# A change to a kernel

A Trainium2 kernel in raw Bass. Each change is traced through the code before it is run; then its result is given, and at the end why.

## The inputs

From the reference program:

~~~python
kernel_name = 'mk_prb_d4_jaxref_r8_4963f0'
~~~

The reference program's inputs, by name, type and shape:

~~~text
L0_attn_hidden_states: float32 [2, 2048, 128]
L0_attn_in_proj_w: float32 [128, 512]
L0_attn_conv_w: float32 [256, 4]
L0_attn_conv_b: float32 [256]
L0_attn_x_proj_w: float32 [256, 96]
L0_attn_dt_proj_w: float32 [64, 256]
L0_attn_dt_proj_b: float32 [256]
L0_attn_dt_ln_w: float32 [64]
L0_attn_b_ln_w: float32 [16]
L0_attn_c_ln_w: float32 [16]
L0_attn_A_log: float32 [256, 16]
L0_attn_D_skip: float32 [256]
L0_attn_out_proj_w: float32 [256, 128]
L0_attn_input_ln_w: float32 [128]
L0_attn_pre_moe_ln_w: float32 [128]
L0_attn_gate_w: float32 [128, 512]
L0_attn_up_w: float32 [128, 512]
L0_attn_down_w: float32 [512, 128]
L0_ffn_gate_w: float32 [32, 128]
L0_ffn_expert_gate: float32 [32, 64, 128]
L0_ffn_expert_up: float32 [32, 64, 128]
L0_ffn_expert_down: float32 [32, 128, 64]
L0_ffn_shared_gate_w: float32 [64, 128]
L0_ffn_shared_up_w: float32 [64, 128]
L0_ffn_shared_down_w: float32 [128, 64]
L1_attn_attention_mask: int32 [4, 512]
L1_attn_Wk: float32 [128, 128]
L1_attn_bk: float32 [128]
L1_attn_Wka: float32 [128, 128]
L1_attn_bka: float32 [128]
L1_attn_Wv: float32 [128, 128]
L1_attn_bv: float32 [128]
L1_attn_gamma: float32 [128]
L1_attn_beta: float32 [128]
L1_ffn_router_w: float32 [128, 4]
L1_ffn_router_b: float32 [4]
L1_ffn_load_balancer: float32 [4]
L1_ffn_sw_w1: float32 [128, 512]
L1_ffn_sw_w3: float32 [128, 512]
L1_ffn_sw_w2: float32 [512, 128]
L1_ffn_me_eq_w: float32 [128, 128]
L1_ffn_me_eq_b: float32 [128]
L1_ffn_me_wv: float32 [128, 128]
L1_ffn_me_bv: float32 [128]
L1_ffn_me_wo: float32 [128, 128]
L1_ffn_me_bo: float32 [128]
L1_ffn_me_c1w: float32 [128, 256]
L1_ffn_me_c1b: float32 [256]
L1_ffn_me_c2w: float32 [256, 128]
L1_ffn_me_c2b: float32 [128]
L1_ffn_ce_syn_w: float32 [128, 128]
L1_ffn_ce_syn_b: float32 [128]
L1_ffn_ce_wv: float32 [128, 128]
L1_ffn_ce_bv: float32 [128]
L1_ffn_ce_wo: float32 [128, 128]
L1_ffn_ce_bo: float32 [128]
L1_ffn_ce_n1g: float32 [128]
L1_ffn_ce_n1b: float32 [128]
L1_ffn_ce_f1w: float32 [128, 256]
L1_ffn_ce_f1b: float32 [256]
L1_ffn_ce_f2w: float32 [256, 128]
L1_ffn_ce_f2b: float32 [128]
L1_ffn_ce_n2g: float32 [128]
L1_ffn_ce_n2b: float32 [128]
L1_ffn_ce_gen_w: float32 [128, 128]
L1_ffn_ce_gen_b: float32 [128]
L1_ffn_ml_w1: float32 [128, 512]
L1_ffn_ml_b1: float32 [512]
L1_ffn_ml_w2: float32 [512, 128]
L1_ffn_ml_b2: float32 [128]
L2_attn_qkv_w: float32 [384, 128]
L2_attn_proj_w: float32 [128, 128]
L2_attn_proj_b: float32 [128]
L2_attn_curvature: float32 [1, 4, 1, 1]
L2_ffn_weight: float32 [128, 128]
L3_attn_Wq: float32 [128, 128]
L3_attn_bq: float32 [128]
L3_attn_Wk: float32 [128, 128]
L3_attn_bk: float32 [128]
L3_attn_Wv: float32 [128, 128]
L3_attn_bv: float32 [128]
L3_attn_Wo: float32 [128, 128]
L3_attn_bo: float32 [128]
L3_ffn_Wq: float32 [128, 512]
L3_ffn_Wkv: float32 [128, 1024]
L3_ffn_Ws: float32 [128, 8]
L3_ffn_Wo: float32 [8, 64, 128]
L3_ffn_bo: float32 [8, 128]
~~~

## The kernel

This version passes the check below. Parts that the changes do not touch are left out, as marked.

~~~python
from contextlib import ExitStack, contextmanager
import numpy as np
import concourse.bass as bass
from concourse import mybir
F32 = mybir.dt.float32
BF16 = mybir.dt.bfloat16
ALU = mybir.AluOpType
ACT = mybir.ActivationFunctionType
AX = mybir.AxisListType
B, S, D = 2, 2048, 128
T = B * S
CH = 512
NC = T // CH
CPB = S // CH
NT = T // 128
# ... lines 16 to 19 left out
        self.at, n = {}, 0
# ... lines 21 to 70 left out
    def sb(self, name, shape, dt=F32):
        return self.stack.enter_context(self.nc.sbuf_tensor(f"{self.name}_{name}", shape, dt))
    def ps(self, name, shape, dt=F32):
        return self.stack.enter_context(self.nc.psum_tensor(f"{self.name}_{name}", shape, dt))
# ... lines 75 to 77 left out
def wait(eng, sem, value, alone=None):
    eng.wait_ge(sem, value)
    if alone is not None:
        eng.sem_inc(alone, 1)
# ... lines 82 to 111 left out
        ps = sc.ps("ps", [128, NC * CH])
# ... lines 113 to 157 left out
        ps = sc.ps("ps", [128, NC * CH])
        ready, act_done, dve_done = sc.sem("ready"), sc.sem("act_done"), sc.sem("dve_done")
        counts = {"act": 0, "dve": 0}
        before = []
# ... lines 162 to 213 left out
def expert_blocks(nc, name, src, blocks, weights, dst, resid, bias=None):
    nb = len(blocks)
    m = [b["gate"].shape[1] for b in blocks]
    twice = [b.get("up") is not None and b.get("sel") is not None for b in blocks]
    with Scope(nc, name) as sc:
# ... lines 219 to 224 left out
        with nc.Block() as block:
            @block.tensor
            def _(pe):
# ... lines 228 to 233 left out
                with pe.Fori(0, NC) as c:
                    for j, blk in enumerate(blocks):
                        if j >= 2:
                            wait(pe, hid_done, c * nb + (j - 1), pe_waits if m[j] < 128 else None)
                        pe.matmul(g_ps[0:m[j], j % 2, :], blk["gate"], cols(src, c), start=True, stop=True).then_inc(gate_ready, 1)
                        if blk.get("up") is not None:
                            last = pe.matmul(u_ps[0:m[j], j % 2, :], blk["up"], cols(src, c), start=True, stop=True)
                        if blk.get("sel") is not None:
                            last = pe.matmul(w_ps[0:m[j], j % 2, :], blk["sel"], cols(weights, c), start=True, stop=True)
                        last.then_inc(factors_ready, 1)
# ... lines 244 to 247 left out
            def _(act):
                with act.Fori(0, NC) as c:
                    for j, blk in enumerate(blocks):
                        wait(act, gate_ready, c * nb + (j + 1))
                        if j >= 2:
                            wait(act, hid_done, c * nb + (j - 1))
# ... lines 254 to 256 left out
            def _(dve):
                dve.sem_inc(out_free, 1)
                steps = Steps(dve, own)
                with steps.loop(NC, sum(twice) + (bias is not None)) as c:
                    for j, blk in enumerate(blocks):
                        wait(dve, act_done, c * nb + (j + 1))
                        wait(dve, factors_ready, c * nb + (j + 1))
                        if j >= 2:
                            wait(dve, down_done, c * nb + (j - 1))
# ... lines 266 to 271 left out
                    wait(dve, down_done, c * nb + nb)
# ... lines 273 to 303 left out
def split3(nc, name, src, dst, rows, part):
    with Scope(nc, name) as sc:
        hi, r1, mid = sc.sb("hi", [rows, T], BF16), sc.sb("r1", [rows, T]), sc.sb("mid", [rows, T], BF16)
# ... lines 307 to 318 left out
def softplus(nc, pre, tmp):
    with Scope(nc, "softplus") as sc:
        own, ln_done, dve_done = sc.sem("act_step"), sc.sem("ln_done"), sc.sem("dve_done")
        with nc.Block() as block:
# ... lines 323 to 334 left out
            def _(dve):
                for h in range(2):
                    for b in range(B):
                        wait(dve, ln_done, h * B + b + 1)
                        p, t = pre[:, h, b * S:(b + 1) * S], tmp[:, b * S:(b + 1) * S]
                        dve.scalar_tensor_tensor(out=p, in0=p, scalar=0.0, in1=t, op0=ALU.max, op1=ALU.add).then_inc(dve_done, 1)
def selective_scan(nc, dt, xs, zs, bc, bc_sel, A, D_skip, ident):
    NSEG = S // SEG
    with Scope(nc, "scan") as sc:
# ... lines 344 to 357 left out
        with nc.Block() as block:
            @block.tensor
            def _(pe):
# ... lines 361 to 371 left out
                def add_up(g, n, first, last):
                    for k in range(2):
                        wait(pe, hc_ready, u(g, n, k) + 3)
                        if first:
                            wait(pe, y_taken, g * 2 + (k + 1))
                        for q in range(SEG // CH):
                            mm = pe.matmul(y_ps[:, k, q * CH:(q + 1) * CH], ident, hC[:, k, q * CH:(q + 1) * CH],
                                           start=first, stop=last)
                        mm.then_inc(hc_used, 1)
# ... lines 381 to 412 left out
            def _(dve):
                dve.sem_inc(b_used, 1)
                dve.sem_inc(c_copied, 1)
                for credit in (scanned, hc_ready, hc_used, y_taken):
                    dve.sem_inc(credit, 2)
# ... lines 418 to 506 left out
def router_logits(pe, ps, src, w, n, biases=None, ones=None):
    for t in range(NT):
        out = ps[:, t * n:(t + 1) * n]
        last = not biases
        mm = pe.matmul(out, src[:, t * 128:(t + 1) * 128], w, start=True, stop=last)
# ... lines 512 to 524 left out
def spread_weights(nc, name, w, e, wT, ident_b):
    with Scope(nc, name) as sc:
        parts = sc.sb("parts", [128, NT, 3 * e], BF16)
        rest = sc.sb("rest", [128, NT, e])
        ps = sc.ps("ps", [128, T], BF16)
        own, parts_done, turned, copied = sc.sem("dve_step"), sc.sem("parts_done"), sc.sem("turned"), sc.sem("copied")
        per = 8
        with nc.Block() as block:
            @block.vector
            def _(dve):
                steps = Steps(dve, own)
                hi, mid, low = (parts[:, :, q * e:(q + 1) * e] for q in range(3))
# ... lines 537 to 539 left out
                dve.tensor_tensor(low, rest[:, :, :], mid, ALU.subtract).then_inc(parts_done, 1)
# ... lines 541 to 551 left out
def route_groups(nc, src, router, tri, w):
    groups, kept, k = 8, 4, 8
    with Scope(nc, "route0") as sc:
# ... lines 555 to 558 left out
        ps = sc.ps("ps", [128, NT * NE0])
        own, logits_ready, scored = sc.sem("dve_step"), sc.sem("logits_ready"), sc.sem("scored")
        maxed = sc.sem("maxed")
        with nc.Block() as block:
# ... lines 563 to 570 left out
            def _(dve):
# ... lines 572 to 589 left out
                dve.tensor_tensor(w, w, total[:, :, :].to_broadcast([128, NT, NE0]), ALU.mult).then_inc(maxed, 1)
# ... lines 591 to 623 left out
def route_softmax(nc, src, router, biases, ones_row, tri, w):
    with Scope(nc, "route1") as sc:
# ... lines 626 to 628 left out
        ps = sc.ps("ps", [128, NT * NE1])
        own, logits_ready, shifted, exped = sc.sem("dve_step"), sc.sem("logits_ready"), sc.sem("shifted"), sc.sem("exped")
        with nc.Block() as block:
# ... lines 632 to 639 left out
            def _(dve):
# ... lines 641 to 645 left out
                dve.tensor_tensor(rank[:, :, :], logit[:, :, :], top[:, :, :].to_broadcast([128, NT, NE1]),
                                  ALU.subtract).then_inc(shifted, 1)
# ... lines 648 to 652 left out
def weighted_sum(nc, name, x, consts, product, wT):
    n = len(consts) + 1
    with Scope(nc, name) as sc:
# ... lines 656 to 660 left out
        with nc.Block() as block:
# ... lines 662 to 675 left out
            def _(dve):
                dve.sem_inc(done, 1)
# ... lines 678 to 698 left out
        ps = sc.ps("ps", [128, 8, CH])
# ... lines 700 to 746 left out
ST = S // 128
# ... lines 748 to 751 left out
        ps = sc.ps("ps", [128, NT * n])
# ... lines 753 to 766 left out
def head_inputs(nc, xn, W, cos, sin, jobs):
# ... lines 768 to 771 left out
    with Scope(nc, "hi") as sc:
# ... lines 773 to 775 left out
        rest, t_rest = sc.sb("rest", [128, 4, CH]), sc.sb("t_rest", [128, 4, CH])
# ... lines 777 to 786 left out
        with nc.Block() as block:
# ... lines 788 to 803 left out
            def _(act):
# ... lines 805 to 817 left out
                def highs(n):
                    act.wait_ge(scaled, n + 1)
                    act.activation(part(parts, n, 0), a[:, n % 4, :], ACT.Copy).then_inc(high, 1)
                    act.activation(part(t_parts, n, 0), time[:, n % 4, :], ACT.Copy).then_inc(t_high, 1)
                def mids(n):
                    act.wait_ge(rested, n + 1)
                    act.activation(part(parts, n, 1), rest[:, n % 4, :], ACT.Copy).then_inc(mid, 1)
# ... lines 825 to 829 left out
            def _(dve):
# ... lines 831 to 853 left out
                def rests(n):
                    dve.wait_ge(high, n + 1)
                    if n >= 4:
                        dve.wait_ge(low, n - 3)
                    dve.tensor_tensor(rest[:, n % 4, :], a[:, n % 4, :], part(parts, n, 0), ALU.subtract).then_inc(rested, 1)
                def lows(n):
                    dve.wait_ge(mid, n + 1)
                    dve.tensor_tensor(part(parts, n, 2), rest[:, n % 4, :], part(parts, n, 1), ALU.subtract).then_inc(low, 1)
# ... lines 862 to 864 left out
            def _(pool):
                def rests(n):
# ... lines 867 to 869 left out
                    pool.tensor_tensor(t_rest[:, n % 4, :], time[:, n % 4, :], part(t_parts, n, 0), ALU.subtract).then_inc(t_rested, 1)
                def lows(n):
                    pool.wait_ge(t_mid, n + 1)
                    pool.tensor_tensor(part(t_parts, n, 2), t_rest[:, n % 4, :], part(t_parts, n, 1), ALU.subtract).then_inc(t_low, 1)
# ... lines 874 to 886 left out
def store_rows(nc, name, m, n, dram, ident_b, negate):
    with Scope(nc, name) as sc:
        parts, rest = sc.sb("parts", [128, 3, n], BF16), sc.sb("rest", [128, n])
        turned_sb = sc.sb("turned", [128, 3, 2, 128], BF16)
        ps = sc.ps("ps", [128, 3, 2, 128], BF16)
        own, split, turned, copied, stored = (sc.sem(k) for k in ("dve_step", "split", "turned_", "copied", "stored"))
        pieces = [(o, min(128, n - o)) for o in range(0, n, 128)]
        with nc.Block() as block:
            @block.vector
            def _(dve):
# ... lines 897 to 902 left out
                dve.tensor_tensor(parts[:, 2, :], rest[:, :], parts[:, 1, :], ALU.subtract).then_inc(split, 1)
# ... lines 904 to 907 left out
            def _(pe):
                pe.wait_ge(split, 1)
# ... lines 910 to 922 left out
def load_stacks(sp, q_dst, k_dst, qd, kd, head, b, sem, rows=HD, at=0):
# ... lines 924 to 928 left out
def row_extremes(nc, name, loads, rows, heads, m, op, mask, ident_b):
    with Scope(nc, name) as sc:
        q, k = sc.sb("q", [64 + rows, 2, S], BF16), sc.sb("k", [64 + rows, 2, S], BF16)
        mt = sc.sb("mt", [128, 2, ST])
        ps = sc.ps("ps", [128, 2, S])
# ... lines 934 to 937 left out
        with nc.Block() as block:
# ... lines 939 to 947 left out
            def _(pe):
                pe.sem_inc(scored, 2 * ST)
# ... lines 950 to 965 left out
            def _(dve):
                dve.sem_inc(reduced, 2)
                with dve.Fori(0, B * pairs) as hp:
                    for p in range(2):
                        for i in range(ST):
                            dve.wait_ge(scored, (hp * 2 + p) * ST + (i + 1 + 2 * ST))
                            n = (i + 1) * 128
                            dve.tensor_reduce(mt[:, p, i:i + 1], ps[:, i % 2, 0:n], AX.X, op).then_inc(reduced, 1)
# ... lines 974 to 977 left out
def causal_pass(nc, name, loads, rows, pairs, head0, values, o_dram, z_dram, mask_b, ident_b, chain=None):
    nh = 2 * len(STEPS)
    SP_RING, P_RING = 3, 4
    with Scope(nc, name) as sc:
# ... lines 982 to 985 left out
        s_ps, o_ps = sc.ps("s_ps", [128, SP_RING, 2, CH]), sc.ps("o_ps", [128, CH])
# ... lines 987 to 989 left out
        alone, sp_waits = sc.sem("pool_waits"), sc.sem("sp_waits")
        n_dma = [0]
        ch = chain(sc, P, s_ps) if chain else None
        with nc.Block() as block:
            @block.sync
            def _(sp):
                with sp.Fori(0, pairs) as hp:
# ... lines 997 to 1003 left out
                    wait(sp, o_copied, hp * CPB + (CPB + 1), sp_waits)
# ... lines 1005 to 1009 left out
                    wait(sp, o_stored, (hp + 1) * 128, sp_waits)
# ... lines 1011 to 1020 left out
            def _(pe):
                pe.sem_inc(summed, nh)
# ... lines 1023 to 1059 left out
            def _(act):
# ... lines 1061 to 1063 left out
                act.sem_inc(exped, SP_RING)
                with act.Fori(0, pairs) as hp:
                    for n in range(nh):
# ... lines 1067 to 1069 left out
                        act.activation(P[:, n % P_RING, :, lo:CH], s_ps[:, n % SP_RING, :, lo:CH], ACT.Exp).then_inc(exped, 1)
            @block.vector
            def _(dve):
                dve.sem_inc(o_copied, 1)
# ... lines 1074 to 1131 left out
def hyperbolic(nc, C, W, qd, kd, qtd, ktd, m_hyp, values, o_dram, z_dram, io, ident_b, masks):
# ... lines 1133 to 1137 left out
    with Scope(nc, "hyp") as sc:
# ... lines 1139 to 1155 left out
        def chain(sc2, P, s_ps):
# ... lines 1157 to 1164 left out
            RING = 3
# ... lines 1166 to 1169 left out
            def pe_part(pe, hp, s_ps):
                for qc in range(CPB):
                    for half in range(2):
                        n = qc * 2 + half
                        if n == 0:
                            pe.wait_ge(freed, hp * (2 * len(STEPS)) + RING)
                        if n >= RING:
                            pe.wait_ge(m_done, hp * 8 + (n - RING + 1))
# ... lines 1178 to 1182 left out
            def dve_part(dve, hp, nh, scored, exped, collect):
                for n in range(8):
                    dve.wait_ge(spread, hp * 8 + (n + 1))
                    dve.tensor_copy(mb[:, n // 2, 2 * (n % 2):2 * (n % 2) + 2, :], s_ps[:, n % RING, :, :]).then_inc(m_done, 1)
                dve.wait_ge(m_done, hp * 8 + 8)
                def clip(n):
# ... lines 1189 to 1191 left out
                    dve.tensor_scalar(a[:, n % 4, :, lo:], s_ps[:, n % RING, :, lo:], least, None, ALU.max).then_inc(freed, 1)
                    dve.wait_ge(freed, hp * nh + (n + 1 + RING))
# ... lines 1194 to 1205 left out
                def shift(n):
# ... lines 1207 to 1209 left out
                    dve.tensor_tensor(u[:, n % 4, :, lo:], u[:, n % 4, :, lo:], mb[:, qc, 2 * half:2 * half + 2, lo:],
                                      ALU.subtract).then_inc(shifted, 1)
                def hide(n):
# ... lines 1213 to 1217 left out
                    else:
                        dve.sem_inc(exped, 1)
# ... lines 1220 to 1235 left out
            def act_part(act, pairs, nh, scored, exped, summed):
                act.sem_inc(exped, RING)
                act.sem_inc(freed, RING)
                act.sem_inc(exp_raw, 4)
# ... lines 1240 to 1269 left out
                        for f, at in ((root, n + 2), (exps, n), (cosh, n + 2), (score, n + 2)):
                            if at < nh:
                                f(hp, at)
                                f(hp, at + 1)
            return dict(load=load_m, pe=pe_part, dve=dve_part, act=act_part, freed=freed)
# ... lines 1275 to 1281 stand in the diff
    N_LOOP = (NHD - FIRST) // LOOP
    with Scope(nc, "cs") as sc:
        q, k = sc.sb("q", [128, 2, S], BF16), sc.sb("k", [128, 2, S], BF16)
        E = sc.sb("E", [128, E_RING, 2, HALF])
        neg, z = sc.sb("neg", [128, 2, G, 2]), sc.sb("z", [128, 2, G, 2])
# ... lines 1287 to 1293 stand in the diff
        summed, r_copied, own, cleared = sc.sem("summed"), sc.sem("r_copied"), sc.sem("dve_step"), sc.sem("cleared")
        sp_waits, alone = sc.sem("sp_waits"), sc.sem("dve_waits")
        n_dma = 4 * NP
        class Segment:
            def __init__(self, it, n_heads):
                self.n, self.it = n_heads, it
                self.head0 = 0 if it is None else FIRST
            def count(self, per_head, n):
                at = self.head0 * per_head + n
                return at if self.it is None else self.it * (LOOP * per_head) + at
# ... lines 1304 to 1307 left out
        def segments(eng, emit):
            emit(Segment(None, FIRST))
            with eng.Fori(0, N_LOOP) as it:
                emit(Segment(it, LOOP))
        with nc.Block() as block:
            @block.sync
            def _(sp):
                def get(it, p):
                    head = it * 2 + p
                    for base in (0, 64):
                        for slot in range(NP):
                            at = slice(base + slot * HD, base + (slot + 1) * HD)
                            for dst, src, stack in ((q, qd, Q_STACK), (k, kd, K_STACK)):
# ... lines 1321 to 1327 stand in the diff
                get(0, 0)
                get(0, 1)
                with sp.Fori(0, NHD // 2 - 1) as it:
                    for p in range(2):
                        wait(sp, scored, (it * 2 + (p + 1)) * (2 * ST), sp_waits)
                        get(it + 1, p)
                        put(it, p)
                for p in range(2):
                    put(NHD // 2 - 1, p)
                for p in range(2):
                    sp.wait_ge(r_stored[p], 16 * (NHD // 2) + 16)
            @block.tensor
            def _(pe):
                def score(seg, t, h):
                    p, i, u = (t // ST) % 2, t % ST, 2 * t + h
                    if i == 0 and h == 0:
                        pe.wait_ge(loaded[p], seg.count(8 * n_dma, (t // ST // 2 + 1) * 16 * n_dma))
                    pe.wait_ge(exped, seg.count(2 * ST, u + 1))
                    for c in range(2):
                        half = slice(64 * c, 64 * c + 64)
                        at = slice((2 * h + c) * CH, (2 * h + c + 1) * CH)
                        mm = pe.matmul(s_ps[:, seg.slot(u, RING, 2), c * CH:(c + 1) * CH], k[half, p, i * 128:(i + 1) * 128],
                                       q[half, p, at], start=True, stop=True)
                    mm.then_inc(scored, 1)
# ... lines 1352 to 1362 stand in the diff
                def emit(seg):
# ... lines 1364 to 1376 stand in the diff
                def emit(seg):
                    for t in seg.tiles():
                        j, g = t % G, (t // G) % 2
                        if seg.it is not None or t >= E_RING:
                            act.wait_ge(summed, seg.count(ST, t - E_RING + 1))
                        for h in range(2):
                            u = 2 * t + h
                            act.wait_ge(maxed, seg.count(2 * ST, u + 1))
                            act.activation(E[:, seg.slot(t, E_RING), h, :], s_ps[:, seg.slot(u, RING, 2), :], ACT.Exp,
                                           bias=neg[:, g, j, h:h + 1], accum_out=z[:, g, j, h:h + 1]).then_inc(exped, 1)
                        if j == G - 1:
                            act.wait_ge(gap_ready, seg.count(ST // G, t // G + 1))
                            act.activation(gap[:, :, :], gap[:, :, :], ACT.Exp).then_inc(gap_exped, 1)
                segments(act, emit)
            @block.vector
            def _(dve):
# ... lines 1393 to 1399 stand in the diff
                PER_GROUP = 4
                def gaps(seg, t):
                    g = (t // G) % 2
                    steps(dve.tensor_reduce(low[:, :, 0], neg[:, g, :, :], AX.X, ALU.min))
                    if seg.it is not None or t >= G:
                        dve.wait_ge(w_ready, seg.count(ST // G, t // G))
                    dve.tensor_tensor(gap[:, :, :], low[:, :, :].to_broadcast([128, G, 2]), neg[:, g, :, :],
                                      ALU.subtract).then_inc(gap_ready, 1)
                def weights(seg, t):
                    g = (t // G) % 2
                    dve.wait_ge(gap_exped, seg.count(ST // G, t // G + 1))
                    steps(dve.tensor_tensor(z[:, g, :, :], z[:, g, :, :], gap[:, :, :], ALU.mult))
                    steps(dve.tensor_reduce(total[:, :, 0], z[:, g, :, :], AX.X, ALU.add))
                    steps(dve.reciprocal(total[:, :, :], total[:, :, :]))
                    if seg.it is not None or t >= 2 * G:
                        dve.wait_ge(summed, seg.count(ST, t // G * G - G))
                    dve.tensor_tensor(w[:, g, :, :], gap[:, :, :], total[:, :, :].to_broadcast([128, G, 2]),
                                      ALU.mult).then_inc(w_ready, 1)
                def collect(seg, e):
# ... lines 1419 to 1425 stand in the diff
                        for t in seg.tiles():
                            for h in range(2):
                                u, j, g = 2 * t + h, t % G, (t // G) % 2
                                dve.wait_ge(scored, seg.count(2 * ST, u + 1))
                                dve.tensor_reduce(neg[:, g, j, h:h + 1], s_ps[:, seg.slot(u, RING, 2), :], AX.X, ALU.max,
                                                  negate=True).then_inc(maxed, 1)
                                if j == G - 1 and h == 1:
                                    wait(dve, maxed, seg.count(2 * ST, u + 1), alone)
# ... lines 1434 to 1440 stand in the diff
                        assert steps.k == PER_GROUP * groups - 3, steps.k
                    else:
                        steps.base, steps.k = seg.it * (PER_GROUP * groups) + (PER_GROUP * FIRST * ST // G - 3), 0
                        done()
                        assert steps.k == PER_GROUP * groups, steps.k
                segments(dve, emit)
                steps.base, steps.k = PER_GROUP * (NHD * ST // G) - 3, 0
                last = Segment(N_LOOP - 1, LOOP)
                weights(last, LOOP * ST - 1)
                collect(last, LOOP - 1)
def embed_attention(nc, x, xn, C, W, io):
    with Scope(nc, "l3a") as sc:
# ... lines 1453 to 1466 left out
        load(nc, "load_r", [(r[c * HD:(c + 1) * HD, :].rearrange("x (e t) -> x e t", t=128),
                             spread[c].unsqueeze(0).to_broadcast([HD, NT, 128])) for c in range(16)])
# ... lines 1469 to 1474 left out
        ps = sc.ps("ps", [128, NT * NH3])
# ... lines 1476 to 1490 left out
def start_output(nc, x, s, bo, ident, acc):
    with Scope(nc, "start") as sc:
        sT = sc.sb("sT", [NH3, 2, 4, 128])
        s_ps, a_ps = sc.ps("s_ps", [128, 2, CH]), sc.ps("a_ps", [128, 2, 4, 128])
        turned, turned_sb, added, copied = sc.sem("turned"), sc.sem("turned_sb"), sc.sem("added"), sc.sem("copied")
        with nc.Block() as block:
            @block.tensor
            def _(pe):
                for q in range(NT // 4):
                    if q >= 2:
                        pe.wait_ge(turned_sb, q - 1)
                    for t in range(4):
                        mm = pe.transpose(s_ps[0:NH3, q % 2, t * 128:(t + 1) * 128], s[:, 4 * q + t, :], ident)
# ... lines 1504 to 1513 left out
            def _(dve):
                for q in range(NT // 4):
# ... lines 1516 to 1518 left out
                    dve.tensor_copy(sT[:, q % 2, :, :].rearrange("p t n -> p (t n)"), s_ps[0:NH3, q % 2, :]).then_inc(turned_sb, 1)
                    dve.wait_ge(added, q + 1)
                    dve.tensor_copy(acc[:, 4 * q:4 * q + 4, :], a_ps[:, q % 2, :, :]).then_inc(copied, 1)
def dense_attention(nc, qd, kd, vd, s, wo2, ident, acc):
    QUADS, UNITS, AHEAD = 2 * CPB, 8, 11
    N = QUADS * UNITS
    with Scope(nc, "da") as sc:
# ... lines 1526 to 1532 stand in the diff
        ones_f = sc.sb("ones_f", [128, 2])
        psum, zs = sc.sb("psum", [128, 2, CH]), sc.sb("zs", [128, 2, CH])
        rz, w = sc.sb("rz", [128, 4]), sc.sb("w", [128, 2, 4])
        o_sb = sc.sb("o_sb", [128, 2, CH])
        m_ps, s_ps = sc.ps("m_ps", [128, 2, CH]), sc.ps("s_ps", [128, 2, 2, CH])
        o_ps, x_ps = sc.ps("o_ps", [128, CH]), sc.ps("x_ps", [128, CH])
        loaded, cleared = [sc.sem("loaded0"), sc.sem("loaded1")], sc.sem("cleared")
        max_scored, max_reduced = sc.sem("max_scored"), sc.sem("max_reduced")
        neg_ready, turned, rowed = sc.sem("neg_ready"), sc.sem("turned"), sc.sem("rowed")
# ... lines 1542 to 1544 left out
        own, alone, sp_waits, pool_waits = sc.sem("dve_step"), sc.sem("dve_waits"), sc.sem("sp_waits"), sc.sem("pool_waits")
# ... lines 1546 to 1553 left out
        def before(it, quad):
            return (it, quad - 1) if quad else (it - 1, QUADS - 1)
        with nc.Block() as block:
            @block.sync
            def _(sp):
# ... lines 1559 to 1567 left out
                with sp.Fori(0, NH3 - 1) as it:
                    for p in range(2):
                        wait(sp, weighed, it * N + (p + 1) * (N // 2), sp_waits)
                        get(it + 1, p)
            @block.tensor
            def _(pe):
                def maxima(it, g):
                    p, quad, i, h = g // (N // 2), g // UNITS, g % UNITS // 2, g % 2
# ... lines 1576 to 1580 left out
                    for c in range(2):
                        mm = pe.matmul(m_ps[:, c, :], q[half(c), p, tile * 128:(tile + 1) * 128],
                                       k[half(c), p, (2 * h + c) * CH:(2 * h + c + 1) * CH], start=True, stop=True)
                    mm.then_inc(max_scored, 1)
                def score(it, g):
                    p, quad, u = g // (N // 2), g // UNITS, g % UNITS
                    if not (isinstance(it, int) and it * N + g < 2):
                        pe.wait_ge(exped, it * N + (g - 1))
                    if u == 0:
                        pe.wait_ge(rowed, it * QUADS + (quad + 1))
                    for c in range(2):
                        kt = 2 * u + c
                        pe.matmul(s_ps[:, g % 2, c, :], k[half(c), p, kt * 128:(kt + 1) * 128],
                                  q[half(c), p, (quad % CPB) * CH:(quad % CPB + 1) * CH], start=True, stop=False)
                    for c in range(2):
                        mm = pe.matmul(s_ps[:, g % 2, c, :], ones_b[half(c), :], rows[half(c), quad % 2, :], start=False, stop=True)
                    mm.then_inc(scored, 1)
                def weigh(it, g):
                    p, quad, u = g // (N // 2), g // UNITS, g % UNITS
                    pe.wait_ge(exped, it * N + (g + 1))
                    if u == 0 and not (isinstance(it, int) and it * QUADS + quad == 0):
                        pe.wait_ge(o_copied, it * QUADS + quad)
                    for c in range(2):
                        mm = pe.matmul(o_ps[half(c), :], v[:, p, 2 * u + c, :], P[:, g % 4, c, :], start=(u == 0), stop=(u == UNITS - 1))
                    mm.then_inc(weighed, 1)
                def turn(it, quad):
                    pe.wait_ge(neg_ready, it * QUADS + (quad + 1))
                    if not (isinstance(it, int) and it * QUADS + quad < 2):
                        pe.wait_ge(y_added, it * QUADS + (quad - 1))
                    for t in range(4):
                        mm = pe.transpose(x_ps[:, t * 128:(t + 1) * 128], nb[:, t, :, :].rearrange("p c n -> p (c n)"), ident)
                    mm.then_inc(turned, 1)
                def z_sums(it, quad):
                    pe.wait_ge(zs_ready, it * QUADS + (quad + 1))
# ... lines 1615 to 1617 left out
                def project(it, quad):
                    pe.wait_ge(z_read, it * QUADS + (quad + 1))
                    pe.wait_ge(o_copied, it * QUADS + (quad + 1))
# ... lines 1621 to 1624 left out
                def emit(it, first, last):
                    if first:
                        pe.wait_ge(cleared, 3)
                        for g in range(UNITS):
                            maxima(it, g)
                        turn(it, 0)
                        score(it, 0)
                        for g in range(UNITS, AHEAD):
                            maxima(it, g)
# ... lines 1634 to 1640 stand in the diff
                        elif not last:
                            maxima(it + 1, g + AHEAD - N)
                        if g + 1 < N:
                            score(it, g + 1)
                        elif not last:
# ... lines 1646 to 1651 left out
                    if last:
                        pe.wait_ge(y_added, it * QUADS + (QUADS - 1))
                        z_sums(it, QUADS - 1)
                        project(it, QUADS - 1)
                heads(pe, emit)
            @block.scalar
            def _(act):
                def exp(it, g):
# ... lines 1660 to 1663 left out
                    act.activation(P[:, g % 4, :, :], s_ps[:, g % 2, :, :], ACT.Exp).then_inc(exped, 1)
                def copy_rows(it, quad):
                    act.wait_ge(turned, it * QUADS + (quad + 1))
                    act.activation(rows[:, quad % 2, :], x_ps[:, :], ACT.Copy).then_inc(rowed, 1)
                def copy_o(it, quad):
                    act.wait_ge(weighed, it * N + (quad + 1) * UNITS)
                    if not (isinstance(it, int) and it * QUADS + quad < 2):
                        act.wait_ge(y_ready, it * QUADS + (quad - 1))
                    act.activation(o_sb[:, quad % 2, :], o_ps[:, :], ACT.Copy).then_inc(o_copied, 1)
                def emit(it, first, last):
                    if first:
                        copy_rows(it, 0)
                    for g in range(N):
                        quad, u = g // UNITS, g % UNITS
# ... lines 1678 to 1684 stand in the diff
                heads(act, emit)
            @block.gpsimd
            def _(pool):
                def emit(it, first, last):
                    for g in range(N):
                        quad, u = g // UNITS, g % UNITS
# ... lines 1691 to 1693 left out
                        if u == 1:
                            if not (first and quad == 0):
                                wait(pool, zs_ready, it * QUADS + quad, pool_waits)
# ... lines 1697 to 1700 left out
                        if u == UNITS - 1:
                            if not (first and quad < 2):
                                pool.wait_ge(z_ready, it * QUADS + (quad - 1))
# ... lines 1704 to 1707 left out
            def _(dve):
                dve.memset(nb[:, :, :, :], 0.0).then_inc(cleared, 1)
                dve.memset(ones_b[:, :], 1.0).then_inc(cleared, 1)
                dve.memset(ones_f[:, :], 1.0).then_inc(cleared, 1)
                dve.wait_ge(cleared, 3)
                steps = Steps(dve, own)
# ... lines 1714 to 1733 stand in the diff
                    wait(dve, z_read, it * QUADS + (quad + 1), alone)
                    p, first_tile = quad // CPB, (quad // CPB) * ST + (quad % CPB) * 4
                    steps(dve.tensor_tensor(w[:, quad % 2, :].unsqueeze(2), rz[:, :].unsqueeze(2),
                                            s[:, first_tile:first_tile + 4, bass.ds(it, 1)], ALU.mult))
                def add(it, quad):
                    dve.wait_ge(y_ready, it * QUADS + (quad + 1))
# ... lines 1740 to 1745 left out
                def emit(it, first, last):
                    if first:
                        for g in range(AHEAD):
                            maxima(it, g)
                            if g % UNITS == UNITS - 1:
                                split(it, 0)
                    for g in range(N):
                        quad, u = g // UNITS, g % UNITS
# ... lines 1754 to 1766 stand in the diff
                def counted(it, first, last):
                    per = PER_QUAD * QUADS
                    steps.base, steps.k = (0, 0) if first else (it * per + (PER_QUAD - 1 - 1), 0)
                    emit(it, first, last)
                heads(dve, counted)
def project_parts(nc, name, xn, jobs):
    n_stores = 16 * len(jobs[0][3])
    with Scope(nc, name) as sc:
        parts = sc.sb("parts", [128, 2, 3, T], BF16)
        rest = sc.sb("rest", [128, 4, CH])
        ps = sc.ps("ps", [128, 4, CH])
        made, high, rested, mid, low = (sc.sem(n) for n in ("made", "high", "rested", "mid", "low"))
        stored = [sc.sem("stored0"), sc.sem("stored1")]
        steps = [(j, c) for j in range(len(jobs)) for c in range(NC)]
        with nc.Block() as block:
# ... lines 1782 to 1788 left out
            def _(act):
                def middle(n):
                    j, c = steps[n]
                    act.wait_ge(rested, n + 1)
                    act.activation(parts[:, j % 2, 1, c * CH:(c + 1) * CH], rest[:, n % 4, :], ACT.Copy).then_inc(mid, 1)
                for n, (j, c) in enumerate(steps):
# ... lines 1795 to 1797 left out
                    act.activation(parts[:, j % 2, 0, c * CH:(c + 1) * CH], ps[:, n % 4, :],
                                   ACT.Copy if jobs[j][2] is None else ACT.Identity, scale=jobs[j][1],
                                   **({} if jobs[j][2] is None else dict(bias=jobs[j][2]))).then_inc(high, 1)
# ... lines 1801 to 1804 left out
            def _(dve):
                def last(n):
                    j, c = steps[n]
                    dve.wait_ge(mid, n + 1)
                    at = slice(c * CH, (c + 1) * CH)
                    dve.tensor_tensor(parts[:, j % 2, 2, at], rest[:, n % 4, :], parts[:, j % 2, 1, at], ALU.subtract).then_inc(low, 1)
                for n, (j, c) in enumerate(steps):
                    dve.wait_ge(high, n + 1)
# ... lines 1813 to 1815 left out
                    dve.scalar_tensor_tensor(out=rest[:, n % 4, :], in0=ps[:, n % 4, :], scalar=scale if bias is None else bias,
                                             in1=parts[:, j % 2, 0, c * CH:(c + 1) * CH],
                                             op0=ALU.mult if bias is None else ALU.add, op1=ALU.subtract).then_inc(rested, 1)
                    if n >= 2:
                        last(n - 2)
# ... lines 1821 to 1833 left out
def project_values(nc, xn, w, vd):
    G = 8
    with Scope(nc, "pv") as sc:
        V = sc.sb("V", [128, 2, NH3, G, DH3])
        ps = sc.ps("ps", [128, 4, CH])
        made, copied, stored = sc.sem("made"), sc.sem("copied"), [sc.sem("stored0"), sc.sem("stored1")]
        with nc.Block() as block:
# ... lines 1841 to 1856 left out
            def _(sp):
                for g in range(NT // G):
                    sp.wait_ge(copied, G * (g + 1))
                    for h in range(NH3):
                        sp.dma_start(vd[h, :, g * G:(g + 1) * G, :], V[:, g % 2, h, :, :]).then_inc(stored[g % 2], 16)
                for p in range(2):
                    sp.wait_ge(stored[p], 16 * NH3 * (NT // G // 2))
def project_rows(nc, name, xn, jobs):
    steps = [(j, c) for j in range(len(jobs)) for c in range(NC)]
    with Scope(nc, name) as sc:
        out = sc.sb("out", [128, 2, T])
        ps = sc.ps("ps", [128, 4, CH])
# ... lines 1869 to 2069 left out
~~~

## The check

Each version is built for the chip and then run in the instruction-level simulator with its race detector on. The run must end, and the outputs must be finite and agree with the reference within bounds. A version can fail by a data race, a semaphore race, a deadlock, NaN or inf, wrong values, a read of memory that it has not written, or a refusal by the build. The simulator fills memory that was never written with NaN and refuses most reads of bytes that still belong to an earlier tile. The race detector takes semaphore waits and drains, with what follows from them, as order. Queue order serves between TensorE's matmuls and transposes, except in the row-tile case below; on another engine it does not order a compute instruction's write after an earlier compute instruction's read, whatever the distance. It also counts as data races, when nothing orders them, two engines on one PSUM bank and 32-partition quadrant, reads included; two matmuls from different row tiles of one tiling mode into one bank and quadrant; and two Pool instructions in which different Q7 cores both read or both write the same 16 partitions, the cores being counted from each operand's start partition. A wait on an engine's compute instruction covers its earlier compute instructions. Most reads of SBUF or PSUM bytes last written under another tensor's name are refused, padding included.

## Change 1, to the kernel above

~~~diff
--- before.py
+++ after.py
@@ -1275,7 +1275,7 @@
         causal_pass(nc, "hypb", loads, rows, N_HYP // 2, N_DOT, values, o_dram, z_dram, masks["big_kq"], ident_b, chain)
 NH3, DH3, TOP3 = 8, 64, 3
 def column_softmax_sums(nc, qd, kd, r_dram):
-    NHD, G, RING, E_RING = B * 16, 8, 3, 12
+    NHD, G, RING, E_RING, LAG = B * 16, 8, 3, 12, 10
     HALF = S // 2
     rows = NP * HD
     FIRST, LOOP = 2, 6
@@ -1287,7 +1287,7 @@
         low, gap = sc.sb("low", [128, G, 1]), sc.sb("gap", [128, G, 2])
         total, w = sc.sb("total", [128, G, 1]), sc.sb("w", [128, 2, G, 2])
         r_sb = sc.sb("r_sb", [128, 2, CH])
-        s_ps, r_ps = sc.ps("s_ps", [128, RING, HALF]), sc.ps("r_ps", [128, CH])
+        s_ps, r_ps = sc.ps("s_ps", [128, RING, HALF]), sc.ps("r_ps", [128, 2, CH])
         loaded, r_stored = [sc.sem("loaded0"), sc.sem("loaded1")], [sc.sem("r_stored0"), sc.sem("r_stored1")]
         scored, maxed, exped = sc.sem("scored"), sc.sem("maxed"), sc.sem("exped")
         gap_ready, gap_exped, w_ready = sc.sem("gap_ready"), sc.sem("gap_exped"), sc.sem("w_ready")
@@ -1321,7 +1321,7 @@
                                 sp.dma_start(dst[at, p, :], src[stack[slot], :, bass.ds(head, 1), :].rearrange("x e n -> x (e n)"))\
                                   .then_inc(loaded[p], 16)
                 def put(it, p):
-                    wait(sp, r_copied, it * 2 + (p + 2), sp_waits)
+                    wait(sp, r_copied, it * 2 + (p + 1), sp_waits)
                     sp.dma_start(r_dram[bass.ds(it * 2 + p, 1), :].rearrange("e (j n) -> (e j) n", j=4), r_sb[0:128:32, p, :])\
                       .then_inc(r_stored[p], 16)
                 sp.wait_ge(cleared, 2)
@@ -1352,11 +1352,11 @@
                 def add_up(seg, t):
                     i, g = t % ST, (t // G) % 2
                     pe.wait_ge(w_ready, seg.count(ST // G, t // G + 1))
-                    if i == 0:
-                        pe.wait_ge(r_copied, seg.count(1, t // ST + 1))
+                    if i == 0 and (seg.it is not None or t // ST >= 2):
+                        pe.wait_ge(r_copied, seg.count(1, t // ST - 1))
                     for a in range(4):
                         weight = w[:, g, t % G, a // 2:a // 2 + 1].to_broadcast([128, 32])
-                        mm = pe.matmul(r_ps[32 * a:32 * a + 32, :], weight,
+                        mm = pe.matmul(r_ps[32 * a:32 * a + 32, t // ST % 2, :], weight,
                                        E[:, seg.slot(t, E_RING), a // 2, (a % 2) * CH:(a % 2 + 1) * CH],
                                        start=(i == 0), stop=(i == ST - 1))
                     mm.then_inc(summed, 1)
@@ -1364,13 +1364,11 @@
                     for t in seg.tiles():
                         score(seg, t, 0)
                         score(seg, t, 1)
-                        j = t % G
-                        if 3 <= j < 7 and (seg.it is not None or t >= G):
-                            for a in range(2):
-                                add_up(seg, t - j - G + 2 * (j - 3) + a)
+                        if seg.it is not None or t >= LAG:
+                            add_up(seg, t - LAG)
                 segments(pe, emit)
                 last = Segment(N_LOOP - 1, LOOP)
-                for t in range(LOOP * ST - G, LOOP * ST):
+                for t in range(LOOP * ST - LAG, LOOP * ST):
                     add_up(last, t)
             @block.scalar
             def _(act):
@@ -1393,7 +1391,6 @@
                 dve.memset(q[:, :, :], 0.0).then_inc(cleared, 1)
                 dve.memset(k[:, :, :], 0.0).then_inc(cleared, 1)
                 dve.sem_inc(exped, RING)
-                dve.sem_inc(r_copied, 1)
                 for p in range(2):
                     dve.sem_inc(r_stored[p], 16)
                 steps = Steps(dve, own)
@@ -1419,7 +1416,7 @@
                     p = e % 2
                     dve.wait_ge(summed, seg.count(ST, (e + 1) * ST))
                     dve.wait_ge(r_stored[p], seg.count(8, (e // 2 + 1) * 16))
-                    dve.tensor_copy(r_sb[:, p, :], r_ps[:, :]).then_inc(r_copied, 1)
+                    dve.tensor_copy(r_sb[:, p, :], r_ps[:, p, :]).then_inc(r_copied, 1)
                 def emit(seg):
                     groups = seg.n * (ST // G)
                     def done():
@@ -1434,7 +1431,7 @@
                                     gaps(seg, t)
                                 if j == 1 and h == 0 and (seg.it is not None or t >= G):
                                     weights(seg, t - G)
-                                if t % ST == G - 1 and h == 0 and (seg.it is not None or t >= ST):
+                                if t % ST == LAG + 2 and h == 0 and (seg.it is not None or t >= ST):
                                     collect(seg, t // ST - 1)
                     if seg.it is None:
                         done()
@@ -1526,7 +1523,7 @@
         q, k = sc.sb("q", [128, 2, S]), sc.sb("k", [128, 2, S])
         v = sc.sb("v", [128, 2, ST, DH3])
         P = sc.sb("P", [128, 4, 2, CH])
-        mx, neg = sc.sb("mx", [128, 4, 2]), sc.sb("neg", [128, 4])
+        mx, neg = sc.sb("mx", [128, 2, 4, 2]), sc.sb("neg", [128, 4])
         high, mid, rest = sc.sb("high", [128, 4], BF16), sc.sb("mid", [128, 4], BF16), sc.sb("rest", [128, 4])
         nb = sc.sb("nb", [128, 4, 2, 64])
         rows, ones_b = sc.sb("rows", [128, 2, CH], BF16), sc.sb("ones_b", [128, 128], BF16)
@@ -1634,7 +1631,7 @@
                     for g in range(N):
                         quad, u = g // UNITS, g % UNITS
                         lag = not (first and quad == 0)
-                        if u == 6 and not (last and quad == QUADS - 1):
+                        if u == 7 and not (last and quad == QUADS - 1):
                             turn(*((it, quad + 1) if quad + 1 < QUADS else (it + 1, 0)))
                         if g + AHEAD < N:
                             maxima(it, g + AHEAD)
@@ -1678,7 +1675,7 @@
                         exp(it, g)
                         if u == 0 and not (first and quad == 0):
                             copy_o(*before(it, quad))
-                        if u == 6 and not (last and quad == QUADS - 1):
+                        if u == 7 and not (last and quad == QUADS - 1):
                             copy_rows(*((it, quad + 1) if quad + 1 < QUADS else (it + 1, 0)))
                     if last:
                         copy_o(it, QUADS - 1)
@@ -1714,20 +1711,23 @@
                 PER_QUAD = 7
                 def maxima(it, g):
                     dve.wait_ge(max_scored, it * N + (g + 1))
-                    dve.tensor_reduce(mx[:, g % UNITS // 2, g % 2:g % 2 + 1], m_ps[:, :, :].rearrange("p c n -> p (c n)"), AX.X, ALU.max,
+                    dve.tensor_reduce(mx[:, g // UNITS % 2, g % UNITS // 2, g % 2:g % 2 + 1], m_ps[:, :, :].rearrange("p c n -> p (c n)"), AX.X, ALU.max,
                                       negate=True).then_inc(max_reduced, 1)
                 def split(it, quad):
                     wait(dve, max_reduced, it * N + (quad + 1) * UNITS, alone)
-                    steps(dve.tensor_reduce(neg[:, :], mx[:, :, :], AX.X, ALU.min))
+                    steps(dve.tensor_reduce(neg[:, :], mx[:, quad % 2, :, :], AX.X, ALU.min))
                     steps(dve.tensor_copy(high[:, :], neg[:, :]))
                     if not (isinstance(it, int) and it * QUADS + quad == 0):
                         dve.wait_ge(turned, it * QUADS + quad)
-                    steps(dve.tensor_copy(nb[:, :, :, 0], high[:, :].unsqueeze(2).to_broadcast([128, 4, 2])))
+                    twice = [128, 4, 2]
                     steps(dve.tensor_tensor(rest[:, :], neg[:, :], high[:, :], ALU.subtract))
+                    steps(dve.tensor_tensor(nb[:, :, :, 0], neg[:, :].unsqueeze(2).to_broadcast(twice), rest[:, :].unsqueeze(2).to_broadcast(twice),
+                                            ALU.subtract))
                     steps(dve.tensor_copy(mid[:, :], rest[:, :]))
-                    steps(dve.tensor_copy(nb[:, :, :, 1], mid[:, :].unsqueeze(2).to_broadcast([128, 4, 2])))
-                    dve.tensor_tensor(nb[:, :, :, 2], rest[:, :].unsqueeze(2).to_broadcast([128, 4, 2]),
-                                      mid[:, :].unsqueeze(2).to_broadcast([128, 4, 2]), ALU.subtract).then_inc(neg_ready, 1)
+                    steps(dve.tensor_tensor(nb[:, :, :, 2], rest[:, :].unsqueeze(2).to_broadcast(twice), mid[:, :].unsqueeze(2).to_broadcast(twice),
+                                            ALU.subtract))
+                    dve.tensor_tensor(nb[:, :, :, 1], rest[:, :].unsqueeze(2).to_broadcast(twice), nb[:, :, :, 2],
+                                      ALU.subtract).then_inc(neg_ready, 1)
                 def weights(it, quad):
                     dve.wait_ge(z_ready, it * QUADS + (quad + 1))
                     dve.reciprocal(rz[:, :], x_ps[:, 0:8:2]).then_inc(z_read, 1)
@@ -1754,13 +1754,13 @@
                         at, m = (it, g + AHEAD) if g + AHEAD < N else (it + 1, g + AHEAD - N)
                         if not last or g + AHEAD < N:
                             maxima(at, m)
-                            if m % UNITS == UNITS - 1:
-                                split(at, m // UNITS)
                         if not (first and quad == 0):
                             if u == 3:
                                 weights(*before(it, quad))
                             if u == 5:
                                 add(*before(it, quad))
+                        if u == 5 and not (last and quad == QUADS - 1):
+                            split(*((it, quad + 1) if quad + 1 < QUADS else (it + 1, 0)))
                     if last:
                         weights(it, QUADS - 1)
                         add(it, QUADS - 1)
~~~

### Trace

**Step 1. The hunks.**
- `column_softmax_sums`: `LAG = 10` is added.
- `r_ps` grows from one bank to `[128, 2, CH]`.
- `put` waits `r_copied >= it*2 + p + 1`, formerly `+2`.
- `add_up` waits `r_copied` at `i == 0` for the head two back, and writes bank `t // ST % 2`.
- PE `emit` issues one `add_up(t - LAG)` per tile. The tail covers the last ten.
- The credit `dve.sem_inc(r_copied, 1)` goes.
- `collect` reads `r_ps[:, p, :]` and moves to `t % ST == 12`.
- `dense_attention`: `mx` gets two slots. `turn` and `copy_rows` move from `u == 6` to `u == 7`.
- `split` rebuilds `nb` by subtraction, with another op order, and moves to `u == 5` after `add`.

**Step 2. PSUM space.** `s_ps` is 3 × 1024 × 4 = 12288 B, six banks. `r_ps` is 2 × 2048 = 4096 B. The sum is 16384 B, exactly eight banks. `dense_attention` holds 2+4+1+1 = 8 banks in its own scope. No printed line keeps a PSUM tensor live around `cs`.

**Step 3. Tiles covered by `add_up`.** ST = 16, NHD = 32, FIRST = 2, LOOP = 6, N_LOOP = 5. The first segment has t = 0..31 and adds tiles 0..21. Loop trip 0 has t = 0..95 and adds -10..85, globally 22..117. Trip 1 starts globally at 128 - 10 = 118. The tail adds 86..95 of the last trip. Every tile is added once.

Do negative tiles index rightly? For t = -10, `t % ST` = 6 and global tile 22 has i = 6. `(t // G) % 2` = 0 and global group 2 is even. `t // ST % 2` = 1 and global head 1 is odd. `head0 = 2` and LOOP = 6 are even, so the bank parity holds. The body of `slot` is left out; the earlier code also gave it negative tiles down to -8.

**Step 4. E ring and w.** ACT at tile t waits `summed >= t - 11`, so `add_up(t-12)` is done; PE issues that after score(t-2). Score(t,1) needs exp of unit 2t-2, tile t-1, which needs `add_up(t-13)`, issued earlier. No cycle there.

Group n's weights are made by DVE at tile 8n+9 (`j == 1`). The first use, `add_up(8n)`, is issued at tile 8n+10, after the scores DVE needs. The weights wait `summed >= 8n-8`, met by `add_up(8n-9)`, issued at tile 8n+1. This protects slot w[g] from group n-2. At loop t = 1 the count is 32 - 16 = 16, which matches n = 3. For the final call, t = 95 gives 80 locally, and PE has added up to 85 before its tail. E is complete because `w_ready` follows `gap_exped`, which follows ACT's exps.

**Step 5. `r_ps` reuse.** Head H starts at PE tile 16H+10 and needs head H-2 copied, so `r_copied >= H-1`. Loop trip 0, head 0 is global head 2: `count(1, -1)` = 2 - 1 = 1, correct. Trip 3, local head 2 is global 22: 18 + 2 + 1 = 21, correct. Heads 0 and 1 use fresh banks and skip the wait. The copy of H-2 stands at DVE tile 16(H-1)+12, earlier than PE's need.

`collect(H-1)` waits `summed >= 16H`, whose last `add_up` is issued at tile 16H+9, before DVE's tile 16H+12. While DVE reads bank (H-1)%2, PE writes bank H%2, and returns only after `r_copied`. No shared bank and quadrant is touched at once. Each `a` has its own quadrant, so each `start` clears only its own bits there, by the Trainium skill's PSUM page.

**Step 6. SP.** With the credit gone, head 2it+p copied means `r_copied` = 2it+p+1, exactly the new wait. Could SP stall the loads? `put(it,0)` needs tile 12 of head 2it+1, already loaded. `put(it,1)` needs tile 12 of head 2it+2, loaded by `get(it+1,0)` just before. In `collect`, e = -1 in trip 0 gives `count(8, 0)` = 16, which is the `r_stored[1]` credit before any store. The last head's copy follows the tail adds, and the last `put` waits 32.

**Step 7. Step counts in `cs`.** Only `collect` moved, and its printed body calls no `steps`. The asserted totals stand.

**Step 8. `mx` slots.** At g = 8Q+5 DVE first runs `maxima` for m = 8Q+16, quad Q+2, slot Q%2. `split(Q+1)` then reads slot (Q+1)%2, complete since m = 8Q+15 at u = 4. With one slot this would have clobbered unit 0; the second slot closes it. Is the old read of slot Q%2 ordered before that write? `split(Q)` wrapped its reduce in `steps`, whose result `tensor_copy(high…)` reads at once, so the wait must be inside the call; its body is left out. Rewrites across quads follow the `max_reduced` wait. QUADS = 8 is even, so slots agree across iterations.

Coverage: the prologue splits quad 0; u = 5 of quads 0..6 splits 1..7; quad 7 splits (it+1, 0), whose unit 7 was reduced at g = 60. The last iteration skips it.

**Step 9. `steps` in dense.** Split has reduce, high, rest, nb0, mid, nb2: six, as before. Weights add one, giving seven. At the start of iteration `it`, 6(8it+1) + (8it-1) = 56it+5, which is `PER_QUAD - 1 - 1` above the base.

**Step 10. Hazards in `split`.** `nb` and `rest` are written after `turned >= it*QUADS+quad`. That turn waited `neg_ready`, which the previous split's final op raised, so its reads of `rest` and nb2 are done. `neg`, `high` and `mid` are last read by ops inside `steps`. The final op reads nb2 after its step and raises `neg_ready`; PE thus sees all three columns.

Values: `rest = neg - high` is exact for a bf16 rounding, so `neg - rest` returns high exactly. nb2 = rest - mid is exact, and rest - nb2 is mid. Shapes of the three subtracts into `nb` are all `[128,4,2]` in SBUF, fp32 but for the bf16 `mid`, and 2-input VectorE ops start in the same quadrant.

**Step 11. Move to u = 7.** `turn(Q+1)` needs `neg_ready` from DVE u = 5. DVE there needs max scores for g = 5, issued by PE before, and `y_ready` of quad Q-1. PE lines with `project` are left out, but the old `turn` at u = 6 already waited for `y_added >= Q`, so `project` stands earlier. PE `maxima` at u = 6 needs the reduction DVE made before `split`. No cycle.

ACT runs `copy_rows` after exp(8Q+7), whose score was issued one iteration earlier. PE's score(8Q+8) in the same iteration waits `rowed`, after `turn`. That wait also keeps the next `z_sums` off `x_ps` until ACT has read it. `turn` waits `y_added`, so DVE has left the bank. `rows[(Q+1)%2]` was last read for quad Q-1, finished before the scores ACT has waited on.

**Step 12. Weighing.** No fault was met. The riskiest new access is DVE's read of `r_ps[:, p, :]` beside PE's next head; the `t // ST % 2` bank and `pe.wait_ge(r_copied, seg.count(1, t // ST - 1))` close it. The remaining risk lies in left-out lines such as `slot` and the PSUM neighbours. A pass is expected.

Verdict before the run: it passes the check (chance of passing: 90 in 100).

### Result

The version passed the check. It also gave the right result on a Trainium2 chip.

## Why change 1 passed

A near version failed with a data race:

~~~text
RaceCondition: Single-core race (core 0)
READ(da_mx) without proper synchronization with prior op WRITE(da_mx) which is DVE instruction #4418, but this READ is only synchronized with DVE instructions through #4417.
Prior Instruction I-24760 : DVE TensorReduce wait:S[da_max_scored]>=17 out=[dt.float32@da_mx_set:[[8, 128], [1, 1]]] in=[dt.float32@da_m_ps_set:[[1024, 128], [1, 1024]]] op=AluOpType.max axis=AxisListType.X negate=True  update:S[da_max_reduced]++1
Current Instruction I-24763 : DVE TensorReduce out=[dt.float32@da_neg_set:[[4, 128], [1, 4]]] in=[dt.float32@da_mx_set:[[8, 128], [2, 4], [1, 2]]] op=AluOpType.min axis=AxisListType.X  update:S[da_dve_step]++1
~~~

From that version to this one:

~~~diff
--- before.py
+++ after.py
@@ -1524,5 +1524,5 @@
         v = sc.sb("v", [128, 2, ST, DH3])
         P = sc.sb("P", [128, 4, 2, CH])
-        mx, neg = sc.sb("mx", [128, 4, 2]), sc.sb("neg", [128, 4])
+        mx, neg = sc.sb("mx", [128, 2, 4, 2]), sc.sb("neg", [128, 4])
         high, mid, rest = sc.sb("high", [128, 4], BF16), sc.sb("mid", [128, 4], BF16), sc.sb("rest", [128, 4])
         nb = sc.sb("nb", [128, 4, 2, 64])
@@ -1712,9 +1712,9 @@
                 def maxima(it, g):
                     dve.wait_ge(max_scored, it * N + (g + 1))
-                    dve.tensor_reduce(mx[:, g % UNITS // 2, g % 2:g % 2 + 1], m_ps[:, :, :].rearrange("p c n -> p (c n)"), AX.X, ALU.max,
+                    dve.tensor_reduce(mx[:, g // UNITS % 2, g % UNITS // 2, g % 2:g % 2 + 1], m_ps[:, :, :].rearrange("p c n -> p (c n)"), AX.X, ALU.max,
                                       negate=True).then_inc(max_reduced, 1)
                 def split(it, quad):
                     wait(dve, max_reduced, it * N + (quad + 1) * UNITS, alone)
-                    steps(dve.tensor_reduce(neg[:, :], mx[:, :, :], AX.X, ALU.min))
+                    steps(dve.tensor_reduce(neg[:, :], mx[:, quad % 2, :, :], AX.X, ALU.min))
                     steps(dve.tensor_copy(high[:, :], neg[:, :]))
                     if not (isinstance(it, int) and it * QUADS + quad == 0):
~~~

The likeliest break is in `dense_attention`, where `split` moved to `u == 5`, behind a further `maxima`. At g = 5 of the first iteration, DVE reduces m = 5 + 11 = 16, the first unit of quad 2. It then runs `split(0, 1)`, whose wait is `max_reduced` >= 16, so the seventeenth reduction is not covered.

The near version has one `mx` slot. Its prior instruction I-24760 carries `S[da_max_scored]>=17` and writes one element. I-24763, the `ALU.min` reduce of `split`, reads all eight elements (`[2, 4], [1, 2]`), synchronized only through #4417 while the write is #4418. That single slot would also hold a quad 2 maximum in quad 1's minimum; the effect on the output is not run.

Here `mx[:, g // UNITS % 2, ...]` puts m = 16 in slot 0, and `mx[:, quad % 2, :, :]` reads slot 1 for quad 1. The 16 reductions waited for are then enough. In the kernel before the change, `split` stood directly after unit 7, so no later reduction came between.

The rule is in the message and in the Trainium skill's VectorE page: queue order alone does not make a same-engine read after write on VectorE safe. The `r_ps` part holds through two banks and the `r_copied` wait for the head two back.

The trace in hindsight. Step 8 decided it: it put m = 8Q+16 before `split(Q+1)`, and named the clobbering of unit 0 that a single slot would bring, which the near version's message confirms at Q = 0. The recounts agree: 16384 B of PSUM, global tiles 22 to 117 in trip 0, `r_copied` 21 for head 22, and 56it+5 steps. Step 8 inferred the wait inside `steps` from its use, step 3 left the body of `slot` open, and step 11 placed `project` and the wait in PE's `maxima` without their printed lines. The pass settles these doubts for the checked run; the right result on the chip was reported as well.

To carry over. When a consumer on the same engine is moved behind a later producer of its buffer, compare its wait count with the number of writes now issued before it. If the later write is of a value that the consumer is not to read, it must land in another slot than the one read, or the consumer must stand before it again; a wait or an explicit drain would order the two but still leave the wrong value in the slot.
